# A change to a kernel

A Trainium2 kernel in raw Bass. Each change is traced through the code before it is run; then its result is given, and at the end why.

## The inputs

From the reference program:

~~~python
kernel_name = 'mk_vit_tower_d1_tok_img1024_r4_3a5fec'
~~~

The reference program's inputs, by name, type and shape:

~~~text
x: float32 [32, 3, 96, 96]
L0_tok_W_lin: float32 [256, 768]
L0_tok_b_lin: float32 [256]
L0_tok_class_token: float32 [1, 1, 256]
L0_tok_position_embeddings: float32 [1, 37, 256]
L0_attn_Wq: float32 [256, 256]
L0_attn_Wk: float32 [256, 256]
L0_attn_Wv: float32 [256, 256]
L0_attn_Wc: float32 [256, 256]
L0_ffn_w1: float32 [1024, 256]
L0_ffn_conv_w: float32 [1024, 1, 3]
L0_ffn_conv_b: float32 [1024]
L0_ffn_w2: float32 [256, 1024]
~~~

## The kernel

This version passes the check below. Parts that the changes do not touch are left out, as marked.

~~~python
import concourse.bass as bass
from concourse import mybir
from contextlib import ExitStack
def vit_tower(nc: bass.Bass, x, w_lin, b_lin, cls, pos, wq, wk, wv, wc, w1, conv_w, conv_b, w2, out):
    fp32 = mybir.dt.float32
    fp32r = mybir.dt.float32r
    bf16 = mybir.dt.bfloat16
    ALU = mybir.AluOpType
    ACT = mybir.ActivationFunctionType
    AX = mybir.AxisListType
    P = 128
    B, C, H, W = x.shape
    D, F = w_lin.shape
    HID = w1.shape[0]
    PS = 16
    HP, WP = H // PS, W // PS
    L = HP * WP + 1
    KF = F // P
    KD = D // P
    KH = HID // P
    HB = 16
    NHALF = B // HB
    TI = P // L
    SIZES = [9, 9, 9, 5]
    assert sum(SIZES) == B
    G = len(SIZES)
    FIRST = [sum(SIZES[:g]) for g in range(G)]
    T = [n * L for n in SIZES]
    TILES = [[(i * L, min(TI, n - i) * L) for i in range(0, n, TI)] for n in SIZES]
    NT = [len(tiles) for tiles in TILES]
    DONE = [sum(NT[:g]) for g in range(G + 1)]
    TM, NTM = max(T), max(NT)
    R = TI * L
    EPS_LN, EPS_K, EPS_Q = 1e-5, 1e-6, 1e-5
    ROUND = 1.5 * 2.0 ** 23
    QMAX = 127.0
    BANK = 512
    NPAIR = 4
    BY_POOL = (1, 3)
    def tiles(name, g):
        return [(name + "01", g)] + [(name + "2", g)] * (NT[g] > 2)
    def step_uses(g):
        f, e = g - 1, g - 2
        up, down, nxt = f >= 0, e >= 0, g + 1 < G
        use = [("v", g)] + (tiles("f2_", g - 3) if g >= 3 else []) + [("q", g)]
        use += [("emb01", g + 1)] * (nxt and g > 0) + [("xqT", f)] * up + [("w2T",)] * (g == 1)
        use += [("scale", e)] * down + [("x", 1, k) for k in range(KF)] * (g == 0)
        use += [("emb2", g + 1)] * (nxt and NT[min(g + 1, G - 1)] > 2)
        use += [("f1", f, i) for i in range(KH // 2 - 1)] * up + tiles("wc", g)
        use += [("w1T",)] * (g == 0) + [("f1", f, KH // 2 - 1)] * up + (tiles("f2_", e) if g == G - 1 else [])
        return use + [("hnT", g + 1), ("k", g + 1)] * nxt
    ring = [("lin", 0), ("lin", 1)] + [("x", 0, k) for k in range(KF)]
    ring += tiles("emb", 0) + [("wsum",), ("emb01", 1), ("hnT", 0), ("k", 0)]
    ring += [u for g in range(G) for u in step_uses(g)]
    ring += [("xqT", G - 1)] + [("f1", G - 1, i) for i in range(KH // 2)]
    ring += [("scale", G - 2), ("scale", G - 1)] + tiles("f2_", G - 2) + tiles("f2_", G - 1)
    pair_of = {key: n % NPAIR for n, key in enumerate(ring)}
    before = {key: ring[n - NPAIR] for n, key in enumerate(ring) if n >= NPAIR}
    with ExitStack() as ctx:
        def sb(name, shape, dt=fp32):
            return ctx.enter_context(nc.sbuf_tensor(name, shape, dt))
        def channels(name, k, dt=fp32, at=None):
            flat = sb(name, [P, k * TM], dt)[:, :] if at is None else at.bitcast(dt)
            return lambda g: flat[:, :k * T[g]].rearrange("p (k t) -> p k t", k=k)
        def sem(name):
            return ctx.enter_context(nc.semaphore(name))
        x_flat = sb("x_flat", [P, C * PS * W])
        x_sb = x_flat[:HB * HP, :].rearrange("p (c m) -> p c m", c=C)
        x_r = sb("x_r", [HB * HP, C, WP, PS * PS])
        lin_sb = sb("lin_sb", [P, KD, F])
        linT = sb("linT", [P, KF, D])
        wq_sb, wk_sb, wv_sb, wc_sb = (sb(n, [P, KD, D]) for n in ("wq_sb", "wk_sb", "wv_sb", "wc_sb"))
        w1q = sb("w1q", [P, KH, D], bf16)
        w2q = sb("w2q", [P, KD, HID], bf16)
        w1T = sb("w1T", [P, KD, KH, P], fp32r)
        w2T = sb("w2T", [P, KH, D], bf16)
        cw_sb = sb("cw_sb", [P, KH, 3])
        cb_sb = sb("cb_sb", [P, KH])
        pos_sb = sb("pos_sb", [R, D])
        add_sb = sb("add_sb", [R, D])
        ident = sb("ident", [P, P])
        ident_b = sb("ident_b", [P, P], bf16)
        ones = sb("ones", [P, P])
        image_start = sb("image_start", [P, KD * TM])
        minus_half = sb("minus_half", [P, NTM])
        round_sb = sb("round_sb", [P, 1])
        warm = sb("warm", [P, 1])
        wabs = sb("wabs", [P, 2])
        wmean = sb("wmean", [P, 2])
        wscale = sb("wscale", [P, 2])
        wstep = sb("wstep", [P, 2])
        xT = sb("xT", [P, KF, B * L])
        h1 = sb("h1", [R, 2, NTM, D])
        h2_all = sb("h2", [P, 3, NTM, D])
        h2 = h2_all[:R]
        o_sb = sb("o_sb", [R, 2, NTM, D])
        stats = sb("stats", [R, NTM, 6])
        mv = sb("mv", [R, NTM, 2])
        var1 = sb("var1", [R, NTM])
        nmean1 = sb("nmean1", [R, NTM])
        rstd1 = sb("rstd1", [R, NTM])
        hn = sb("hn", [R, NTM, D])
        hnT = channels("hnT", KD)
        k_sb = channels("k_sb", KD)
        kv_sb = channels("kv_sb", KD)
        ksum = channels("ksum", KD)
        kvsum = channels("kvsum", KD)
        krec = channels("krec", KD)
        mix = channels("mix", KD, fp32, x_flat[:, :KD * TM])
        tq = channels("tq", KD)
        o_t = channels("o_t", KD, fp32, x_flat[:, KD * TM:2 * KD * TM])
        stats2 = sb("stats2", [R, NTM, 6])
        mv2 = sb("mv2", [R, NTM, 2])
        var2 = sb("var2", [R, NTM])
        nmean2 = sb("nmean2", [R, NTM])
        rstd2 = sb("rstd2", [R, NTM])
        cen = sb("cen", [R, NTM, D])
        cmax = sb("cmax", [R, NTM])
        amax1 = sb("amax1", [R, NTM])
        step1 = sb("step1", [R, NTM])
        inv1 = sb("inv1", [R, NTM])
        fac1 = sb("fac1", [R, NTM])
        qr = sb("qr", [R, NTM, D])
        xq = sb("xq", [R, NTM, D])
        even = [t + t % 2 for t in T]
        xq_parts = [sb(name, [P, KD * max(even)], fp32r) for name in ("xq_hi", "xq_lo")]
        hi_padded, lo_padded = (
            lambda g, flat=flat: flat[:, :KD * even[g]].rearrange("p (k t) -> p k t", k=KD) for flat in xq_parts)
        xq_hi, xq_lo = (lambda g, part=part: part(g)[:, :, :T[g]] for part in (hi_padded, lo_padded))
        y_flat = sb("y", [P, KH * TM])
        y = channels("y", KH, fp32, y_flat[:, :])
        act_h = channels("act_h", KH, fp32, x_flat[:, 2 * KD * TM:(2 * KD + KH) * TM])
        hmax = sb("hmax", [P, TM])
        hmax_a = kv_sb(G - 1)[:, 0, :]
        amax2 = sb("amax2", [R, NTM])
        amc2 = sb("amc2", [R, NTM])
        inv2 = sb("inv2", [R, NTM])
        step2 = sb("step2", [R, 2, NTM])
        s_rep = sb("s_rep", [R, NTM, P])
        s_row = sb("s_row", [P, TM])
        z_flat = sb("z", [P, KH * TM])
        z = channels("z", KH, fp32, z_flat[:, :])
        w1_sb = z_flat[:, :KH * D]
        w2_sb = y_flat[:, :KD * HID]
        q2 = channels("q2", KH, bf16)
        spare = xT[:, :, :].rearrange("p k t -> p (k t)")
        last = [spare[:, i * KH * TM:(i + 1) * KH * TM] for i in range(2)] + [spare[:, 2 * KH * TM:2 * KH * TM + KH * TM // 2]]
        act_of, z_of, q2_of = ([buf(g) for g in range(G - 1)] + [channels("", KH, dt, at)(G - 1)] for buf, dt, at in (
            (act_h, fp32, last[0]), (z, fp32, last[1]), (q2, bf16, last[2])))
        pairs = [ctx.enter_context(nc.psum_tensor(f"pair{i}", [P, 2, BANK], fp32)) for i in range(NPAIR)]
        def pair(key):
            return pairs[pair_of[key]]
        x_in = [[sem(f"x_in{h}_{c}") for c in range(C)] for h in range(NHALF)]
        lin_in, attn_w_in, wc_in, w1_in, w2_in, conv_in = (sem(n) for n in (
            "lin_in", "attn_w_in", "wc_in", "w1_in", "w2_in", "conv_in"))
        pos_in, bias_in, cls_in, stored = sem("pos_in"), sem("bias_in"), sem("cls_in"), [sem("stored0"), sem("stored1")]
        ident_z, ident_ok, identb_ok, ones_ok, start_z, start_ok, xT_zero, small_ok, pos_ok = (sem(n) for n in (
            "ident_z", "ident_ok", "identb_ok", "ones_ok", "start_z", "start_ok", "xT_zero", "small_ok", "pos_ok"))
        lin_ps, lin_ok, wabs_ok, wsum_ps, wmean_d, wscale_ok = (sem(n) for n in (
            "lin_ps", "lin_ok", "wabs_ok", "wsum_ps", "wmean_d", "wscale_ok"))
        w1r_d, w2r_d, w1q_ok, w2q_ok, w1T_ps, w1T_ok, w2T_ps, w2T_ok = (sem(n) for n in (
            "w1r_d", "w2r_d", "w1q_ok", "w2q_ok", "w1T_ps", "w1T_ok", "w2T_ps", "w2T_ok"))
        x_ps, emb_ps, hnT_ps, k_ps, v_ps, q_ps, wc_ps, xqT_ps, f1_ps, max_ps, row_ps, f2_ps = (sem(n) for n in (
            "x_ps", "emb_ps", "hnT_ps", "k_ps", "v_ps", "q_ps", "wc_ps", "xqT_ps", "f1_ps", "max_ps", "row_ps",
            "f2_ps"))
        patches_ok, xT_ok, h1_ok, st1_ok, mv1_ok, var1_ok, rstd1_ok, hn_ok, hnT_ok = (sem(n) for n in (
            "patches_ok", "xT_ok", "h1_ok", "st1_ok", "mv1_ok", "var1_ok", "rstd1_ok", "hn_ok", "hnT_ok"))
        k_ok, kv_ok, keps_ok, ksum_ok, kvsum_ok, krec_ok, mix_ok, tq_ok, o_ok = (sem(n) for n in (
            "k_ok", "kv_ok", "keps_ok", "ksum_ok", "kvsum_ok", "krec_ok", "mix_ok", "tq_ok", "o_ok"))
        h2_ok, st2_ok, mv2_ok, var2_ok, rstd2_ok, cen_ok, cmax_ok, am1_ok, amc1_ok, inv1_ok, fac1_ok = (
            sem(n) for n in ("h2_ok", "st2_ok", "mv2_ok", "var2_ok", "rstd2_ok", "cen_ok", "cmax_ok", "am1_ok",
                             "amc1_ok", "inv1_ok", "fac1_ok"))
        qr_ok, xq_ok, hi_ok, lo_ok = (sem(n) for n in ("qr_ok", "xq_ok", "hi_ok", "lo_ok"))
        tap1_ok, tap0_ok, conv_ok, silu_ok, hmax_ok, am2_ok, amc2_ok, inv2_ok, step2_ok, rep_ok, row_ok = (
            sem(n) for n in ("tap1_ok", "tap0_ok", "conv_ok", "silu_ok", "hmax_ok", "am2_ok", "amc2_ok", "inv2_ok",
                             "step2_ok", "rep_ok", "row_ok"))
        z_ok, q2_ok, out_ok, mv_init = sem("z_ok"), sem("q2_ok"), sem("out_ok"), sem("mv_init")
        tap2_ok, tap2_added, zv_ok, regrouped, gate_ok, hmaxh_ok, down_ok, last_ok = (
            sem(n) for n in (
            "tap2_ok", "tap2_added", "zv_ok", "regrouped", "gate_ok", "hmaxh_ok", "down_ok", "last_ok"))
        def emptied(key):
            what, n = key[0], (key[1] if len(key) > 1 else 0)
            two, all_ = DONE[n] + min(2, NT[n]), DONE[n + 1]
            return {
                "lin": (lin_ok, n + 1), "x": (xT_ok, n * KF + key[-1] + 1 if what == "x" else 0),
                "emb01": (h1_ok, two), "emb2": (h1_ok, all_), "hnT": (hnT_ok, n + 1),
                "k": (k_ok, n + 1), "v": (kv_ok, n + 1), "q": (tq_ok, n + 1),
                "wc01": (h2_ok, two), "wc2": (h2_ok, all_), "xqT": (lo_ok, n + 1),
                "wsum": (wmean_d, 1), "w1T": (w1T_ok, 1), "w2T": (w2T_ok, 1),
                "f1": (conv_ok, n * (KH // 2) + key[-1] + 1 if what == "f1" else 0), "scale": (row_ok, n + 1),
                "f2_01": (down_ok, two), "f2_2": (down_ok, all_),
            }[what]
        def by_pool(f, i):
            return i in BY_POOL and (f, i) < (G - 2, KH // 2 - 1)
        def own_taps(f, i):
            return 2 * sum(not by_pool(a, b) for a in range(f + 1) for b in range(KH // 2) if (a, b) < (f, i))
        def by_dve(f):
            return KH // 4 if f == G - 1 else 0
        x_v = x.rearrange("b c (hp p) w -> c b hp (p w)", p=PS)
        xT_v = xT[:, :, :].rearrange("p k (b l) -> p k b l", l=L)
        out_v = out.rearrange("b l d -> (b l) d")
        block = ctx.enter_context(nc.Block())
        @block.sync
        def _(sp):
            def load_x(half):
                for c in range(C):
                    if half >= 1:
                        sp.wait_ge(patches_ok, (half - 1) * C + c + 1)
                    sp.dma_start(x_sb[:, c, :], x_v[c, half * HB:(half + 1) * HB]).then_inc(x_in[half][c], 16)
            sp.dma_start(lin_sb[:, :, :], w_lin.rearrange("(k p) f -> p k f", p=P)).then_inc(lin_in, 16)
            load_x(0)
            for w_sb, w in ((wk_sb, wk), (wv_sb, wv), (wq_sb, wq)):
                sp.dma_start(w_sb[:, :, :], w.rearrange("(k p) e -> p k e", p=P)).then_inc(attn_w_in, 16)
            for i in range(TI):
                sp.dma_start(pos_sb[i * L:(i + 1) * L, :], pos[0]).then_inc(pos_in, 16)
                sp.dma_start(add_sb[i * L + 1:(i + 1) * L, :],
                             b_lin.unsqueeze(0).to_broadcast([L - 1, D])).then_inc(bias_in, 16)
            sp.dma_start(add_sb[0:(TI - 1) * L + 1:L, :], cls[0].to_broadcast([TI, D])).then_inc(cls_in, 16)
            sp.dma_start(w1_sb[:, :], w1.rearrange("(p j) d -> p (j d)", j=KH)).then_inc(w1_in, 16)
            sp.dma_start(w2_sb[:, :].rearrange("p (k h) -> p k h", k=KD),
                         w2.rearrange("(k p) h -> p k h", p=P)).then_inc(w2_in, 16)
            sp.dma_start(wc_sb[:, :, :], wc.rearrange("(k p) e -> p k e", p=P)).then_inc(wc_in, 16)
            sp.dma_start(cw_sb[:, :, :], conv_w.rearrange("(p j) o k -> p j (o k)", j=KH)).then_inc(conv_in, 16)
            sp.dma_start(cb_sb[:, :], conv_b.rearrange("(p j) -> p j", j=KH)).then_inc(conv_in, 16)
            load_x(1)
            for f in range(G):
                start = FIRST[f] * L
                for j, (t0, n) in enumerate(TILES[f]):
                    if f < G - 1:
                        sp.wait_ge(out_ok, DONE[f] + j + 1)
                    else:
                        sp.wait_ge(last_ok, j + 1)
                    sp.dma_start(out_v[start + t0:start + t0 + n, :], o_sb[:n, f % 2, j, :]).then_inc(stored[f % 2], 16)
            for par in range(2):
                sp.wait_ge(stored[par], 16 * sum(NT[par::2]))
        @block.gpsimd
        def _(pool):
            nc.gpsimd.memset(ident[:, :], 0.0).then_inc(ident_z, 1)
            pool.wait_ge(ident_z, 1)
            nc.gpsimd.affine_select(out=ident[:, :], in_=ident[:, :], compare_op=ALU.not_equal, fill=1.0, base=0,
                                    pattern=[[-1, P]], channel_multiplier=1).then_inc(ident_ok, 1)
            nc.gpsimd.memset(xT_v[:, :, :, 0], 0.0).then_inc(xT_zero, 1)
            pool.wait_ge(ident_ok, 1)
            nc.gpsimd.tensor_copy(ident_b[:, :], ident[:, :]).then_inc(identb_ok, 1)
            nc.gpsimd.memset(ones[:, :], 1.0).then_inc(ones_ok, 1)
            nc.gpsimd.memset(round_sb[:, :], ROUND)
            nc.gpsimd.memset(minus_half[:, :], -0.5).then_inc(small_ok, 1)
            nc.gpsimd.memset(image_start[:, :], 1.0).then_inc(start_z, 1)
            pool.wait_ge(start_z, 1)
            nc.gpsimd.memset(image_start[:, :].rearrange("p (i l) -> p i l", l=L)[:, :, 0], 0.0).then_inc(start_ok, 1)
            pool.wait_ge(pos_in, 16 * TI)
            pool.wait_ge(bias_in, 16 * TI)
            pool.wait_ge(cls_in, 16)
            nc.gpsimd.tensor_tensor(pos_sb[:, :], pos_sb[:, :], add_sb[:, :], ALU.add).then_inc(pos_ok, 1)
            def inv_root(var, rstd, var_ok, rstd_ok, g):
                pool.wait_ge(var_ok, g + 1)
                nc.gpsimd.tensor_tensor(rstd[:, :], var[:, :], minus_half[:R, :], ALU.pow).then_inc(rstd_ok, 1)
            def regroup(half):
                for c in range(C):
                    pool.wait_ge(x_in[half][c], 16)
                    pool.wait_ge(x_ps, (half - 1) * KF + (c + 1) * KF // C)
                    nc.gpsimd.tensor_scalar(x_r[:, c, :, :].rearrange("r w (p q) -> r w p q", q=PS),
                                            x_sb[:, c, :].rearrange("r (p w q) -> r w p q", p=PS, q=PS), 1.0, 1.0,
                                            ALU.mult, ALU.mult).then_inc(regrouped, 1)
            def normalise(g):
                if g >= 1:
                    pool.wait_ge(hnT_ps, g)
                pool.wait_ge(rstd1_ok, g + 1)
                for j, (t0, n) in enumerate(TILES[g]):
                    nc.gpsimd.tensor_scalar(hn[:n, j, :], h1[:n, g % 2, j, :], nmean1[:n, j:j + 1],
                                            rstd1[:n, j:j + 1], ALU.add, ALU.mult).then_inc(hn_ok, 1)
            def centre(g):
                if g >= 1:
                    pool.wait_ge(qr_ok, DONE[g])
                pool.wait_ge(var2_ok, g + 1)
                for j, (t0, n) in enumerate(TILES[g]):
                    nc.gpsimd.tensor_scalar(cen[:n, j, :], h2[:n, g % 3, j, :], nmean2[:n, j:j + 1], 1.0, ALU.add,
                                            ALU.mult).then_inc(cen_ok, 1)
            def gate(g):
                pool.wait_ge(tq_ok, g + 1)
                nc.gpsimd.tensor_scalar(tq(g), tq(g), 1.0, 1.0, ALU.add, ALU.mult).then_inc(gate_ok, 1)
                pool.wait_ge(gate_ok, g + 1)
                pool.wait_ge(kvsum_ok, g + 1)
                if g >= 1:
                    pool.wait_ge(o_ok, g)
                nc.gpsimd.tensor_tensor(mix(g), kvsum(g), tq(g), ALU.mult).then_inc(mix_ok, 1)
            def round_tokens(g):
                if g >= 1:
                    pool.wait_ge(xqT_ps, g)
                pool.wait_ge(fac1_ok, g + 1)
                for j, (t0, n) in enumerate(TILES[g]):
                    pool.wait_ge(qr_ok, DONE[g] + j + 1)
                    nc.gpsimd.tensor_scalar(xq[:n, j, :], qr[:n, j, :], -ROUND, step1[:n, j:j + 1], ALU.add,
                                            ALU.mult).then_inc(xq_ok, 1)
            def add_last_tap(f, i):
                pool.wait_ge(conv_ok, f * (KH // 2) + i + 1)
                yv, uv = (t[:, 2 * i:2 * i + 2, :].rearrange("p k (i l) -> p k i l", l=L)[:, :, :, :L - 1]
                          for t in (y(f), act_of[f]))
                nc.gpsimd.tensor_tensor(yv, yv, uv, ALU.add).then_inc(tap2_added, 1)
            def add_residual(f):
                for j, (t0, n) in enumerate(TILES[f]):
                    pool.wait_ge(down_ok, DONE[f] + j + 1)
                    nc.gpsimd.tensor_tensor(o_sb[:n, f % 2, j, :], o_sb[:n, f % 2, j, :], h2[:n, f % 3, j, :],
                                            ALU.add).then_inc(out_ok, 1)
            def scale_hidden(f):
                pool.wait_ge(row_ok, f + 1)
                for i in range(by_dve(f), KH // 2):
                    if 1 <= f < G - 1:
                        pool.wait_ge(q2_ok, KH // 2 * (f - 1) + i + 1)
                    nc.gpsimd.tensor_tensor(z_of[f][:, 2 * i:2 * i + 2, :], act_of[f][:, 2 * i:2 * i + 2, :],
                                            s_row[:, :T[f]].unsqueeze(1).to_broadcast([P, 2, T[f]]),
                                            ALU.mult).then_inc(z_ok, 1)
            pool.wait_ge(small_ok, 1)
            inv_root(var1, rstd1, var1_ok, rstd1_ok, 0)
            normalise(0)
            pool.wait_ge(wscale_ok, 1)
            for n, (w_sb, w_in, r_d) in enumerate(((w1_sb, w1_in, w1r_d), (w2_sb, w2_in, w2r_d))):
                pool.wait_ge(w_in, 16)
                nc.gpsimd.tensor_scalar(w_sb[:, :], w_sb[:, :], wscale[:, n:n + 1], ROUND, ALU.mult,
                                        ALU.add).then_inc(r_d, 1)
                pool.wait_ge(r_d, 1)
                nc.gpsimd.tensor_scalar(w_sb[:, :], w_sb[:, :], -ROUND, 1.0, ALU.add, ALU.mult).then_inc(r_d, 1)
            regroup(1)
            for g in range(G):
                f, e = g - 1, g - 2
                if f >= 0:
                    round_tokens(f)
                gate(g)
                if e >= 0:
                    scale_hidden(e)
                if g + 1 < G:
                    inv_root(var1, rstd1, var1_ok, rstd1_ok, g + 1)
                    normalise(g + 1)
                if g < G - 1:
                    if f >= 0:
                        for i in BY_POOL:
                            add_last_tap(f, i)
                    centre(g)
                    inv_root(var2, rstd2, var2_ok, rstd2_ok, g)
                    if e >= 0:
                        add_residual(e)
            add_last_tap(G - 2, BY_POOL[0])
            centre(G - 1)
            inv_root(var2, rstd2, var2_ok, rstd2_ok, G - 1)
            round_tokens(G - 1)
# ... lines 346 to 350 left out
        def _(pe):
            def take(key):
                if key in before:
                    pe.wait_ge(*emptied(before[key]))
                return pair(key)
            def transpose_lin():
                pe.wait_ge(ident_ok, 1)
                pe.wait_ge(lin_in, 16)
                for n in range(2):
                    ps = take(("lin", n))
                    for k in range(4 * n, min(4 * n + 4, KF)):
                        for d in range(KD):
                            at = (k % 2) * D + d * P
                            last = nc.tensor.transpose(ps[:, (k % 4) // 2, at:at + P], lin_sb[:, d, k * P:(k + 1) * P],
                                                       ident[:, :])
                    last.then_inc(lin_ps, 1)
            def transpose_x(half):
                for k in range(KF):
                    c, f0 = k // 2, (k % 2) * P
                    pe.wait_ge(regrouped if half else patches_ok, c + 1)
                    ps = take(("x", half, k))
                    n = HB * HP
                    for wp in range(WP):
                        at = (wp % 3) * n
                        last = nc.tensor.transpose(ps[:, wp // 3, at:at + n], x_r[:, c, wp, f0:f0 + P], ident[:n, :n])
                    last.then_inc(x_ps, 1)
            def embed(g, j):
                t0, n = TILES[g][j]
                pe.wait_ge(xT_ok, KF * ((FIRST[g] + (t0 + n) // L - 1) // HB + 1))
                ps = take(("emb01" if j == 0 else "emb2", g)) if j != 1 else pair(("emb01", g))
                for k in range(KF):
                    last = nc.tensor.matmul(ps[:n, j % 2, :D], xT[:, k, FIRST[g] * L + t0:FIRST[g] * L + t0 + n], linT[:, k, :],
                                            start=(k == 0), stop=(k == KF - 1))
                last.then_inc(emb_ps, 1)
            def to_channels(g, key, src, src_ok, signal):
                ps = take((key, g))
                for j, (t0, n) in enumerate(TILES[g]):
                    pe.wait_ge(src_ok, DONE[g] + j + 1)
                    for d in range(KD):
                        last = nc.tensor.transpose(ps[:, d, t0:t0 + n], src[:n, j, d * P:(d + 1) * P], ident[:n, :n])
                last.then_inc(signal, 1)
            def project(g, key, w_sb, signal):
                ps = take((key, g))
                pe.wait_ge(hnT_ok, g + 1)
                for e in range(KD):
                    for d in range(KD):
                        last = nc.tensor.matmul(ps[:, e, :T[g]], w_sb[:, d, e * P:(e + 1) * P], hnT(g)[:, d, :],
                                                start=(d == 0), stop=(d == KD - 1))
                last.then_inc(signal, 1)
            def attn_out(g):
                pe.wait_ge(o_ok, g + 1)
                for j, (t0, n) in enumerate(TILES[g]):
                    if j != 1:
                        ps = take(("wc01" if j == 0 else "wc2", g))
                    for d in range(KD):
                        last = nc.tensor.matmul(ps[:n, j % 2, :D], o_t(g)[:, d, t0:t0 + n], wc_sb[:, d, :],
                                                start=(d == 0), stop=(d == KD - 1))
                    last.then_inc(wc_ps, 1)
# ... lines 409 to 421 left out
            def ffn_max(f):
                pe.wait_ge(hmax_ok, f + 1)
                ps = take(("scale", f))
                for j, (t0, n) in enumerate(TILES[f]):
                    last = nc.tensor.transpose(ps[:n, 0, j * P:(j + 1) * P], hmax[:, t0:t0 + n], ident[:, :])
                last.then_inc(max_ps, 1)
            def ffn_row(f):
                pe.wait_ge(rep_ok, f + 1)
                ps = pair(("scale", f))
                for j, (t0, n) in enumerate(TILES[f]):
                    last = nc.tensor.transpose(ps[:, 1, t0:t0 + n], s_rep[:n, j, :], ident[:n, :n])
                last.then_inc(row_ps, 1)
            def ffn_down(f):
                pe.wait_ge(w2T_ok, 1)
                ps = take(("f2_01", f))
                banks = [ps[:, 0], ps[:, 1]] + ([take(("f2_2", f))[:, 0]] if NT[f] > 2 else [])
                for k in range(KH):
                    pe.wait_ge(q2_ok, KH // 2 * f + k // 2 + 1)
                    for ps, (t0, n) in zip(banks, TILES[f]):
                        last = nc.tensor.matmul(ps[:n, :D], q2_of[f][:, k, t0:t0 + n], w2T[:, k, :],
                                                start=(k == 0), stop=(k == KH - 1))
                        if k == KH - 1:
                            last.then_inc(f2_ps, 1)
            def weight_sum():
                pe.wait_ge(wabs_ok, 2)
                pe.wait_ge(ones_ok, 1)
                ps = take(("wsum",))
                nc.tensor.matmul(ps[:, 0, 0:2], ones[:, :], wabs[:, :], start=True, stop=True).then_inc(wsum_ps, 1)
            def transpose_up_weights():
                pe.wait_ge(identb_ok, 1)
                pe.wait_ge(w1q_ok, 1)
                ps = take(("w1T",))[:, :, :].bitcast(bf16)
                for d in range(KD):
                    for k in range(KH):
                        last = nc.tensor.transpose(ps[:, d, k * P:(k + 1) * P], w1q[:, k, d * P:(d + 1) * P],
                                                   ident_b[:, :])
                last.then_inc(w1T_ps, 1)
            def transpose_down_weights():
                pe.wait_ge(w2q_ok, 1)
                ps = take(("w2T",))[:, :, :].bitcast(bf16)
                w2v = w2q[:, :, :].rearrange("p d (c k) -> p d k c", k=KH)
                for k in range(KH):
                    for d in range(KD):
                        at = (k % 4) * D + d * P
                        last = nc.tensor.transpose(ps[:, k // 4, at:at + P], w2v[:, d, k, :], ident_b[:, :])
                last.then_inc(w2T_ps, 1)
            transpose_lin()
# ... lines 469 to 535 left out
            def collect_x(half):
                for k in range(KF):
                    act.wait_ge(x_ps, half * KF + k + 1)
                    n = HB * HP
                    for b in range(2):
                        dst = xT_v[:, k, half * HB:(half + 1) * HB, 1:].rearrange("p b (hp wp) -> p wp b hp", wp=WP)
                        last = nc.scalar.copy(dst[:, 3 * b:3 * b + 3],
                                              pair(("x", half, k))[:, b, :3 * n].rearrange(
                                                  "p (w b h) -> p w b h", w=3, b=HB))
                    last.then_inc(xT_ok, 1)
            def evacuate(key, ps_ready, count, dst, done):
                act.wait_ge(ps_ready, count)
                nc.scalar.copy(dst, pair(key)[:, :, :T[key[1]]]).then_inc(done, 1)
            def keys_exp(g):
                act.wait_ge(k_ps, g + 1)
                if g >= 1:
                    act.wait_ge(ksum_ok, g)
                nc.scalar.activation(k_sb(g), pair(("k", g))[:, :, :T[g]], ACT.Exp).then_inc(k_ok, 1)
            def query_tanh(g):
                act.wait_ge(q_ps, g + 1)
                if g >= 1:
                    act.wait_ge(o_ok, g)
                nc.scalar.activation(tq(g), pair(("q", g))[:, :, :T[g]], ACT.Tanh, scale=0.5).then_inc(tq_ok, 1)
            def scale_tokens(g):
                act.wait_ge(fac1_ok, g + 1)
                if g >= 1:
                    act.wait_ge(xq_ok, DONE[g])
                for j, (t0, n) in enumerate(TILES[g]):
                    nc.scalar.activation(qr[:n, j, :], cen[:n, j, :], ACT.Identity, bias=round_sb[:n, :],
                                         scale=fac1[:n, j:j + 1]).then_inc(qr_ok, 1)
# ... lines 566 to 582 left out
            def silu(f, i):
                act.wait_ge(conv_ok, f * (KH // 2) + i + 1)
                if by_pool(f, i):
                    act.wait_ge(tap2_added, f * len(BY_POOL) + BY_POOL.index(i) + 1)
                if 1 <= f < G - 1:
                    act.wait_ge(z_ok, (f - 1) * (KH // 2) + i + 1)
                    act.wait_ge(hmax_ok, f)
                nc.scalar.activation(act_of[f][:, 2 * i:2 * i + 2, :], y(f)[:, 2 * i:2 * i + 2, :],
                                     ACT.Silu).then_inc(silu_ok, 1)
            def scale_down(f):
                act.wait_ge(step2_ok, f + 1)
                for j, (t0, n) in enumerate(TILES[f]):
                    act.wait_ge(f2_ps, DONE[f] + j + 1)
                    if f >= 2:
                        act.wait_ge(stored[f % 2], 16 * sum(NT[f % 2:f:2]))
                    ps = pair(("f2_01" if j < 2 else "f2_2", f))
                    nc.scalar.activation(o_sb[:n, f % 2, j, :], ps[:n, j % 2, :D], ACT.Copy,
                                         scale=step2[:n, f % 2, j:j + 1]).then_inc(down_ok, 1)
            def scale_row(f):
                act.wait_ge(inv2_ok, f + 1)
                nc.scalar.copy(s_rep[:, :, :], inv2[:, :].unsqueeze(2).to_broadcast([R, NTM, P])).then_inc(rep_ok, 1)
                act.wait_ge(row_ps, f + 1)
                if f >= 1:
                    act.wait_ge(z_ok, f * (KH // 2))
                nc.scalar.copy(s_row[:, :T[f]], pair(("scale", f))[:, 1, :T[f]]).then_inc(row_ok, 1)
            def weight_sums():
                magnitudes = h2_all[:, :, :, :].rearrange("p a b d -> p (a b d)")[:, :KH * D]
                for n, (w_sb, w_in) in enumerate(((w1_sb, w1_in), (w2_sb, w2_in))):
                    act.wait_ge(w_in, 16)
                    if n >= 1:
                        act.wait_ge(wabs_ok, n)
                    nc.scalar.activation(magnitudes, w_sb[:, :], ACT.Abs, accum_out=wabs[:, n:n + 1]).then_inc(wabs_ok, 1)
            def collect_hi(g):
                act.wait_ge(xqT_ps, g + 1)
                if g >= 1:
                    act.wait_ge(f1_ps, g * (KH // 2))
                nc.scalar.copy(xq_hi(g), pair(("xqT", g))[:, :, :T[g]]).then_inc(hi_ok, 1)
# ... lines 620 to 622 left out
            def keys(g):
                if g >= 1:
                    act.wait_ge(q_ps, g)
                evacuate(("hnT", g), hnT_ps, g + 1, hnT(g), hnT_ok)
                if g == 1:
                    act.wait_ge(w1T_ps, 1)
                    nc.scalar.copy(w1T[:, :, :, :].rearrange("p d k c -> p d (k c)"),
                                   pair(("w1T",))[:, :, :].bitcast(bf16)).then_inc(w1T_ok, 1)
                keys_exp(g)
# ... lines 632 to 675 left out
        def _(dve):
            def regroup(half):
                for c in range(C):
                    dve.wait_ge(x_in[half][c], 16)
                    nc.vector.tensor_copy(x_r[:, c, :, :].rearrange("r w (p q) -> r w p q", q=PS),
                                          x_sb[:, c, :].rearrange("r (p w q) -> r w p q", p=PS, q=PS)).then_inc(
                                              patches_ok, 1)
            def embed_add(g, j):
                    t0, n = TILES[g][j]
                    if g >= 2:
                        dve.wait_ge(h2_ok, DONE[g - 1])
                    dve.wait_ge(emb_ps, DONE[g] + j + 1)
                    ps = pair(("emb01" if j < 2 else "emb2", g))
                    nc.vector.tensor_tensor(h1[:n, g % 2, j, :], ps[:n, j % 2, :D], pos_sb[:n, :], ALU.add).then_inc(h1_ok, 1)
            def moments(g, src, src_ok, st, mvv, nmean, var, st_ok, mv_ok, var_ok):
                for j, (t0, n) in enumerate(TILES[g]):
                    if src is h1 and g == 0:
                        continue
                    dve.wait_ge(src_ok, DONE[g] + j + 1)
                    nc.vector.bn_stats(st[:n, j, :], src[:n, g % src.shape[1], j, :]).then_inc(st_ok, 1)
                for j, (t0, n) in enumerate(TILES[g]):
                    dve.wait_ge(st_ok, DONE[g] + j + 1)
                    nc.vector.bn_aggr(mvv[:n, j, :], st[:n, j, :]).then_inc(mv_ok, 1)
                dve.wait_ge(mv_ok, DONE[g + 1])
                nc.vector.tensor_scalar(nmean[:, :], mvv[:, :, 0], -1.0, None, ALU.mult)
                nc.vector.tensor_scalar(var[:, :], mvv[:, :, 1], EPS_LN, None, ALU.add).then_inc(var_ok, 1)
            def key_values(g):
                dve.wait_ge(v_ps, g + 1)
                dve.wait_ge(k_ok, g + 1)
                nc.vector.tensor_tensor(kv_sb(g), pair(("v", g))[:, :, :T[g]], k_sb(g), ALU.mult).then_inc(kv_ok, 1)
                first = k_sb(g).rearrange("p d (i l) -> p d i l", l=L)[:, :, :, 0]
                dve.wait_ge(kv_ok, g + 1)
                nc.vector.tensor_scalar(first, first, EPS_K, None, ALU.add).then_inc(keps_ok, 1)
            def running_sums(g):
                dve.wait_ge(start_ok, 1)
                dve.wait_ge(keps_ok, g + 1)
                nc.vector.tensor_tensor_scan(ksum(g).rearrange("p d t -> p (d t)"), image_start[:, :KD * T[g]],
                                             k_sb(g).rearrange("p d t -> p (d t)"), 0.0, ALU.mult,
                                             ALU.add).then_inc(ksum_ok, 1)
                nc.vector.tensor_tensor_scan(kvsum(g).rearrange("p d t -> p (d t)"), image_start[:, :KD * T[g]],
                                             kv_sb(g).rearrange("p d t -> p (d t)"), 0.0, ALU.mult,
                                             ALU.add).then_inc(kvsum_ok, 1)
            def keys_reciprocal(g, d):
                dve.wait_ge(ksum_ok, g + 1)
                nc.vector.reciprocal(krec(g)[:, d, :], ksum(g)[:, d, :]).then_inc(krec_ok, 1)
            def running_mean(g):
                dve.wait_ge(krec_ok, KD * (g + 1))
                dve.wait_ge(mix_ok, g + 1)
                if g >= 1:
                    dve.wait_ge(wc_ps, DONE[g])
                nc.vector.tensor_tensor(o_t(g), mix(g), krec(g), ALU.mult).then_inc(o_ok, 1)
            def residual(g):
                if g >= 3:
                    dve.wait_ge(out_ok, DONE[g - 2])
                for j, (t0, n) in enumerate(TILES[g]):
                    dve.wait_ge(wc_ps, DONE[g] + j + 1)
                    ps = pair(("wc01" if j < 2 else "wc2", g))
                    nc.vector.scalar_tensor_tensor(h2[:n, g % 3, j, :], ps[:n, j % 2, :D], 0.5, h1[:n, g % 2, j, :], ALU.mult,
                                                   ALU.add).then_inc(h2_ok, 1)
            def token_scales(g):
# ... lines 736 to 749 left out
                nc.vector.tensor_tensor(fac1[:, :], inv1[:, :], rstd2[:, :], ALU.mult)
                nc.vector.tensor_scalar(step1[:, :], step1[:, :], wmean[:R, 0:1], None, ALU.mult).then_inc(fac1_ok, 1)
            def collect_lo(g):
                dve.wait_ge(hi_ok, g + 1)
                nc.vector.tensor_tensor(xq_lo(g), pair(("xqT", g))[:, :, :T[g]], xq_hi(g).bitcast(fp32),
                                        ALU.subtract).then_inc(lo_ok, 1)
# ... lines 756 to 775 left out
            def hidden_max(f, halves=False):
                def over(k0, k1, to):
                    return nc.vector.tensor_reduce(to, act_of[f][:, k0:k1, :].rearrange("p k t -> p t k"), AX.X,
                                                   ALU.max, apply_absolute_value=True)
                if not halves:
# ... lines 781 to 792 left out
            def hidden_scales(f):
                dve.wait_ge(max_ps, f + 1)
                ps = pair(("scale", f))
                for j, (t0, n) in enumerate(TILES[f]):
                    last = nc.vector.tensor_reduce(amax2[:n, j:j + 1], ps[:n, 0, j * P:(j + 1) * P], AX.X, ALU.max)
                last.then_inc(am2_ok, 1)
                dve.wait_ge(am2_ok, f + 1)
                nc.vector.tensor_scalar(amc2[:, :], amax2[:, :], EPS_Q, 1.0 / QMAX, ALU.max, ALU.mult).then_inc(amc2_ok, 1)
                dve.wait_ge(amc2_ok, f + 1)
                nc.vector.reciprocal(inv2[:, :], amc2[:, :]).then_inc(inv2_ok, 1)
                nc.vector.tensor_scalar(step2[:, f % 2, :], amc2[:, :], wmean[:R, 1:2], None, ALU.mult).then_inc(step2_ok, 1)
            def quantise_hidden(f, i0=0, i1=KH // 2):
                for i in range(by_dve(f)):
# ... lines 806 to 818 left out
            def finish_last():
                f = G - 1
                dve.wait_ge(step2_ok, G)
                for j, (t0, n) in enumerate(TILES[f]):
                    dve.wait_ge(f2_ps, DONE[f] + j + 1)
                    if f >= 2:
                        dve.wait_ge(stored[f % 2], 16 * sum(NT[f % 2:f:2]))
                    ps = pair(("f2_01" if j < 2 else "f2_2", f))
                    nc.vector.scalar_tensor_tensor(o_sb[:n, f % 2, j, :], ps[:n, j % 2, :D], step2[:n, f % 2, j:j + 1],
                                                   h2[:n, f % 3, j, :], ALU.mult, ALU.add).then_inc(last_ok, 1)
            regroup(0)
            for flat in xq_parts:
                nc.vector.memset(flat[:, :].bitcast(fp32), 0.0)
            for t in (mv, mv2, cmax, amax2):
                last = nc.vector.memset(t[:, :, :] if len(t.shape) == 3 else t[:, :], 1.0)
            last.then_inc(mv_init, 1)
            dve.wait_ge(mv_init, 1)
            def first_moments(g):
                moments(g, h1, h1_ok, stats, mv, nmean1, var1, st1_ok, mv1_ok, var1_ok)
            def second_moments(g):
                moments(g, h2, h2_ok, stats2, mv2, nmean2, var2, st2_ok, mv2_ok, var2_ok)
            def clip_weights(w_sb, wqq, r_d, ok):
                dve.wait_ge(r_d, 2)
                nc.vector.tensor_scalar(wqq[:, :, :].rearrange("p a b -> p (a b)"), w_sb[:, :], 1.0, -1.0, ALU.min,
                                        ALU.max).then_inc(ok, 1)
# ... lines 844 to 914 left out
_INS = ['x', 'L0_tok_W_lin', 'L0_tok_b_lin', 'L0_tok_class_token', 'L0_tok_position_embeddings', 'L0_attn_Wq',
        'L0_attn_Wk', 'L0_attn_Wv', 'L0_attn_Wc', 'L0_ffn_w1', 'L0_ffn_conv_w', 'L0_ffn_conv_b', 'L0_ffn_w2']
_OUTS = [((32, 37, 256), 'float32')]
def kernel(**inputs):
# ... lines 919 to 924 left out
    for name in _INS:
        a = _np.ascontiguousarray(inputs[name])
        arrays[f"in_{name}_dram"] = a
        args.append(nc.dram_tensor(f"in_{name}_dram", a.shape, _mybir.dt.from_np(a.dtype), kind="ExternalInput").ap())
    for i, (shape, dtype) in enumerate(_OUTS):
        dt = _mybir.dt.from_np(_np.dtype(dtype))
        args.append(nc.dram_tensor(f"out_{i}_dram", shape, dt, kind="ExternalOutput").ap())
    vit_tower(nc, *args)
    r = _run(nc, [arrays], core_ids=[0])
    got = tuple(r.results[0][f"out_{i}_dram"] for i in range(len(_OUTS)))
    return got[0]
~~~

## The check

Each version is built for the chip and then run in the instruction-level simulator with its race detector on. The run must end, and the outputs must be finite and agree with the reference within bounds. A version can fail by a data race, a semaphore race, a deadlock, NaN or inf, wrong values, a read of memory that it has not written, or a refusal by the build. The simulator fills memory that was never written with NaN and refuses most reads of bytes that still belong to an earlier tile.

## Change 1, to the kernel above

~~~diff
--- before.py
+++ after.py
@@ -21,7 +21,7 @@
     HB = 16
     NHALF = B // HB
     TI = P // L
-    SIZES = [9, 9, 9, 5]
+    SIZES = [8, 9, 9, 6]
     assert sum(SIZES) == B
     G = len(SIZES)
     FIRST = [sum(SIZES[:g]) for g in range(G)]
@@ -59,8 +59,10 @@
     with ExitStack() as ctx:
         def sb(name, shape, dt=fp32):
             return ctx.enter_context(nc.sbuf_tensor(name, shape, dt))
-        def channels(name, k, dt=fp32, at=None):
+        def channels(name, k, dt=fp32, at=None, pitch=None):
             flat = sb(name, [P, k * TM], dt)[:, :] if at is None else at.bitcast(dt)
+            if pitch:
+                return lambda g: flat[:, :k * pitch].rearrange("p (k t) -> p k t", k=k)[:, :, :T[g]]
             return lambda g: flat[:, :k * T[g]].rearrange("p (k t) -> p k t", k=k)
         def sem(name):
             return ctx.enter_context(nc.semaphore(name))
@@ -128,8 +130,8 @@
             lambda g, flat=flat: flat[:, :KD * even[g]].rearrange("p (k t) -> p k t", k=KD) for flat in xq_parts)
         xq_hi, xq_lo = (lambda g, part=part: part(g)[:, :, :T[g]] for part in (hi_padded, lo_padded))
         y_flat = sb("y", [P, KH * TM])
-        y = channels("y", KH, fp32, y_flat[:, :])
-        act_h = channels("act_h", KH, fp32, x_flat[:, 2 * KD * TM:(2 * KD + KH) * TM])
+        y = channels("y", KH, fp32, y_flat[:, :], TM)
+        act_h = channels("act_h", KH, fp32, x_flat[:, 2 * KD * TM:(2 * KD + KH) * TM], TM)
         hmax = sb("hmax", [P, TM])
         hmax_a = kv_sb(G - 1)[:, 0, :]
         amax2 = sb("amax2", [R, NTM])
@@ -139,10 +141,10 @@
         s_rep = sb("s_rep", [R, NTM, P])
         s_row = sb("s_row", [P, TM])
         z_flat = sb("z", [P, KH * TM])
-        z = channels("z", KH, fp32, z_flat[:, :])
+        z = channels("z", KH, fp32, z_flat[:, :], TM)
         w1_sb = z_flat[:, :KH * D]
         w2_sb = y_flat[:, :KD * HID]
-        q2 = channels("q2", KH, bf16)
+        q2 = channels("q2", KH, bf16, pitch=TM)
         spare = xT[:, :, :].rearrange("p k t -> p (k t)")
         last = [spare[:, i * KH * TM:(i + 1) * KH * TM] for i in range(2)] + [spare[:, 2 * KH * TM:2 * KH * TM + KH * TM // 2]]
         act_of, z_of, q2_of = ([buf(g) for g in range(G - 1)] + [channels("", KH, dt, at)(G - 1)] for buf, dt, at in (
~~~

### Trace

1. The hunks in order.
 - `SIZES` becomes `[8, 9, 9, 6]`: alters `FIRST`, `T`, `TILES`, `even`, and perhaps `NT`, `DONE`, `ring`.
 - `channels` gains `pitch`: a view cut from rows of `pitch` elements, then `[:, :, :T[g]]`.
 - `y` and `act_h` get pitch `TM`.
 - `z` and `q2` get pitch `TM`. The `last` buffers keep `channels("", KH, dt, at)(G - 1)`, without a pitch.

2. Constants. The output `(32, 37, 256)` gives B=32, L=37, D=256, KD=2; with `PS = 16` the 36 patches are 6x6 (WP=6 fits `wp // 3` over two banks). With three channels KF=6, and the w1T banks of 1024 bf16 fit KH=8. TI=3, R=111. The sum is 32, so the assert holds. `T` = [296, 333, 333, 222], TM=333 as before.

3. Do the counts move? Eight images tile as 3+3+2, nine as 3+3+3, six as 3+3: `NT` = [3,3,3,2]. The old 9,9,9,5 gave 3,3,3,2. So `DONE` = [0,3,6,9,11], the ring, `pair_of`, `emptied` and every semaphore target built from them are numerically the same. The `stored` totals are 16·6 and 16·5 as before. No wait can become unmeetable from this.

4. `embed` depends on `FIRST` = [0, 8, 17, 26]. Group 1's tiles hold images 8-10, 11-13, 14-16. For j=2 the wait is `KF * ((8 + 9 - 1)//16 + 1)` = 12, both halves; for j=0 and j=1 it is 6. Formerly group 1's last tile was 15-17, also 12, and the first two also 6. Group 0 (0-7) waits for 6, groups 2 and 3 for 12. Image 16 is the only one of half 1 in group 1, and its tile waits for it. The ring puts `("emb01", 1)` before `("x", 1, k)` and `("emb2", 1)` after, which still fits.

5. Partial rows. Group 0's third tile now has 74 rows, and it comes first, so rows 74-110 of column 2 have no older data. Does anything read them unwritten? `nc.vector.tensor_scalar(nmean[:, :], mvv[:, :, 0], ...)` reads full `mv`; `hidden_scales` reads full `amax2`. Both, with `mv2` and `cmax`, are filled by `for t in (mv, mv2, cmax, amax2)` with 1.0 over all rows. `var` becomes 1+1e-5, `pow` is finite, `inv2` is written full, and `s_rep` copies full `inv2`. `h1`, `h2`, `cen`, `qr`, `xq`, `hn`, `o_sb` are read with `[:n]` in the printed lines. `token_scales` is partly left out; its printed `fac1` and `step1` lines use full small tensors. Those fills cover every full-height read that is printed.

6. Pitched views. For f=0, y(0) block i starts at 2i·333, and so do y(1), y(2), y(3). The largest offset is 7·333+296 = 2627, within 2664. `w1_sb` and `w2_sb` take 2048 elements at the same bases; groups 0-2 start their blocks where the old T=333 packing did, so the early handover from weights to y and z covers no new block. `act_h` ends at 12·333 = 3996 of x_flat's 4608. Arguments land right: the fifth positional of `channels` is `pitch`, and `q2` has `at=None`, so it allocates k·TM bf16 as before.

7. Would blockwise waits still protect reuse? `silu(1, i)` writes act block i after `z_ok` reaches i+1; that count says z(0, i) has read act(0) block i, at elements 666i to 666i+629. act(1) block i takes 666i to 666i+665. The blocks coincide, so no unread block is overwritten. `scale_hidden(1)` on z waits `q2_ok` i+1 in the same alignment. Without the pitch, block 0 of group 1 (0-665) would reach into group 0's block 1 at 592; the pitch removes exactly that.

8. Last group. `act_of[3]` is packed at 8·222 = 1776 elements of spare from 0; z from 2664 to 4440; q2 from 5328, 888 words, ending at 6216. xT has 6·32·37 = 7104. Both operands in `silu(3, i)` have shape [P, 2, 222], with different row steps, which is two free dims each. The earlier content, xT, is last read by embed for group 3, whose results feed everything leading to silu(3). y(3) now has step 333 and meets y(2) block for block, as y(1) and y(2) met before.

9. Could a view fail to rearrange or have too many dims? `add_last_tap` splits `(i l)` with T a multiple of 37: [P, 2, 8, 36] for f=0, steps 333, 37, 1. At T=333 the first two could be folded, at 296 not. That is three free dims; the Trainium skill's VectorE page on scalar operands names the tensor-tensor layout as three 3-D patterns, and `regroup` on the same Pool queue already uses three free dims. `hidden_max` permutes `p k t -> p t k` without merging. The merges `p d t -> p (d t)` act only on `ksum`, `kvsum`, `k_sb`, `kv_sb`, which keep packed rows. conv_middle, conv_sides and quantise_hidden are left out partly; no guess about them.

10. Padding of `xq_hi`/`xq_lo`. `even` = [296, 334, 334, 222]. Group 1's pad for k=0 is element 333, which group 0 filled with its k=1 token 37. So the pad is no longer zero. Does it reach a result? A moving column only makes its own output column, and column 333 lies past `T`. It holds finite data either way; the k=1 pad at 667 is still the memset zero. The old group 3 (185, even 186) already had stale pads of this kind. ffn_up is left out, but 334 fits a 512-column bank. `collect_hi` waits for `f1_ps` of the earlier group before rewriting.

11. Packed single buffers. `hnT` is rewritten after `q_ps` g, `k_sb` after `ksum_ok` g, `tq` and `mix` after `o_ok` g, `o_t` after `wc_ps` DONE[g]. Each counts the whole preceding group, so a changed row length inside the buffer cannot expose a part. `image_start` has its zeros every 37 elements and KD·T is a multiple of 37: the scans reset at 296 and at 222 as well.

12. Smaller users. `hmax_a` is [P, 222] from `kv_sb(3)` and matches T[3]. `ffn_down` takes q2 columns `t0:t0+n` at pitch 333: for f=0, n is at most 111, and the last tile is 222 to 296. bf16 rows at an odd pitch start at a multiple of two bytes, which is the element rule. DRAM rows: `FIRST[f] * L` gives 0, 296, 629, 962, and 962+222 = 1184 = 32·37. Buffer sizes depend on TM, R and NTM, all unchanged, apart from no growth in `even`'s maximum of 334.

13. Weighing. Counts and rings are untouched, the only half-crossing tile has its full wait, and the new layout keeps block alignment. The riskiest new access is `silu(1, i)` over act_h after the shorter group 0; `act.wait_ge(z_ok, (f - 1) * (KH // 2) + i + 1)` with the common pitch closes it. The remaining doubt is in the left-out conv and quantise lines, should they merge k with t. The forecast is a pass.

Verdict before the run: it passes the check (chance of passing: 85 in 100).

### Result

The version passed the check.

## Why change 1 passed

A near version failed with a data race:

~~~text
RaceCondition: Single-core race (core 0)
WRITE(x_flat) without proper synchronization with prior op READ(x_flat) which is Pool instruction #59, but this WRITE is only synchronized with Pool instructions through #58.
Prior Instruction I-212 :  PL TensorTensor out=[dt.float32@z_set+1184:[[2664, 128], [1, 592]]] in=[dt.float32@x_flat_set+2516:[[4608, 128], [1, 592]], dt.float32@s_row_set:[[333, 128], [0, 2], [1, 296]]] op=AluOpType.mult  update:S[z_ok]++1
[cut]
~~~

From that version to this one:

~~~diff
--- before.py
+++ after.py
@@ -60,6 +60,8 @@
         def sb(name, shape, dt=fp32):
             return ctx.enter_context(nc.sbuf_tensor(name, shape, dt))
-        def channels(name, k, dt=fp32, at=None):
+        def channels(name, k, dt=fp32, at=None, pitch=None):
             flat = sb(name, [P, k * TM], dt)[:, :] if at is None else at.bitcast(dt)
+            if pitch:
+                return lambda g: flat[:, :k * pitch].rearrange("p (k t) -> p k t", k=k)[:, :, :T[g]]
             return lambda g: flat[:, :k * T[g]].rearrange("p (k t) -> p k t", k=k)
         def sem(name):
@@ -129,6 +131,6 @@
         xq_hi, xq_lo = (lambda g, part=part: part(g)[:, :, :T[g]] for part in (hi_padded, lo_padded))
         y_flat = sb("y", [P, KH * TM])
-        y = channels("y", KH, fp32, y_flat[:, :])
-        act_h = channels("act_h", KH, fp32, x_flat[:, 2 * KD * TM:(2 * KD + KH) * TM])
+        y = channels("y", KH, fp32, y_flat[:, :], TM)
+        act_h = channels("act_h", KH, fp32, x_flat[:, 2 * KD * TM:(2 * KD + KH) * TM], TM)
         hmax = sb("hmax", [P, TM])
         hmax_a = kv_sb(G - 1)[:, 0, :]
@@ -140,8 +142,8 @@
         s_row = sb("s_row", [P, TM])
         z_flat = sb("z", [P, KH * TM])
-        z = channels("z", KH, fp32, z_flat[:, :])
+        z = channels("z", KH, fp32, z_flat[:, :], TM)
         w1_sb = z_flat[:, :KH * D]
         w2_sb = y_flat[:, :KD * HID]
-        q2 = channels("q2", KH, bf16)
+        q2 = channels("q2", KH, bf16, pitch=TM)
         spare = xT[:, :, :].rearrange("p k t -> p (k t)")
         last = [spare[:, i * KH * TM:(i + 1) * KH * TM] for i in range(2)] + [spare[:, 2 * KH * TM:2 * KH * TM + KH * TM // 2]]
~~~

Group 0 now has `T` = 296 against 333 for group 1, while `act_h` is shared and handed over pair by pair: `act.wait_ge(z_ok, (f - 1) * (KH // 2) + i + 1)` in `silu` waits only until pairs 0 to i of the group before have been read. That is enough only if pair i of the new group meets no later pair of the old one. `act_h = channels(..., TM)` with `[:, :, :T[g]]` gives that: every pair starts at 666i.

In the near version, rows were packed by `T[g]`. The message's Pool read starts at x_flat 2516 = 1332 + 1184, so it is group 0's pair 2, act elements 1184 to 1775, with the matching output at z 1184. Packed group 1's pair 1 occupies 666 to 1331, which overlaps it at 1184 to 1331. A wait for `z_ok` at 2, the per-pair count for pair 1, covers pairs 0 and 1 only, which fits "only synchronized with Pool instructions through #58". The cut message does not name the writer. It is not `silu(1, 1)`: that also waits for `tap2_added` at 3, which `add_last_tap(1, 1)` raises on Pool after all of `scale_hidden(0)`, so it is synchronised past #59. Likely it is the left-out tap write into `act_of`, which `add_last_tap(1, 1)` reads; its wait is not printed.

The rule comes from the code: a per-block wait protects a block only where the new block meets no old block that the wait does not count. In the kernel before the change groups 0 to 2 all had T = 333, so packed blocks coincided; group 3 had its own act buffer.

On a chip. No chip run of this version is shown, and a pass in the simulator leaves that open.

The trace in hindsight. The forecast was right. Step 7 decided it: it named the per-pair waits and the overlap from 592 that a packed layout would bring. One number there is false: "elements 666i to 666i+629". The second row starts at 666i+333 and has 296 elements, so the last is 666i+628; the argument stands. For `act_h`, step 7 covers `silu` only, while the tap product that `add_last_tap` reads from `act_of` is written in left-out lines. Steps 5, 9 and 10 lean on left-out token_scales, conv, quantise_hidden and ffn_up. The result settles those doubts for the simulator: full-height reads of partial tiles, any merge of k with t in the conv or quantise code, and the stale pad at element 333. No second fault was named.

To carry over. When group sizes change in a buffer that successive groups share and release block by block, compute each block's byte range for both groups and check that the new block meets no old block that the wait does not count; a fixed row pitch gives this where packed rows that get longer from one group to the next, as from 296 to 333 here, do not.
